# A change to a kernel

A Trainium2 kernel in raw Bass. Each change is traced through the code before it is run; then its result is given, and at the end why.

## The inputs

The reference program's inputs, by name, type and shape:

~~~text
x: float32 [2, 512, 128]
ctx_1024: float32 [2, 154, 128]
L0_xattn_sa_ln_g: float32 [128]
L0_xattn_sa_ln_b: float32 [128]
L0_xattn_sa_in_w: float32 [384, 128]
L0_xattn_sa_in_b: float32 [384]
L0_xattn_sa_out_w: float32 [128, 128]
L0_xattn_sa_out_b: float32 [128]
L0_xattn_ca_q_ln_g: float32 [128]
L0_xattn_ca_q_ln_b: float32 [128]
L0_xattn_ca_kv_ln_g: float32 [128]
L0_xattn_ca_kv_ln_b: float32 [128]
L0_xattn_ca_in_w: float32 [384, 128]
L0_xattn_ca_in_b: float32 [384]
L0_xattn_ca_out_w: float32 [128, 128]
L0_xattn_ca_out_b: float32 [128]
L0_xattn_moe_ln_g: float32 [128]
L0_xattn_moe_ln_b: float32 [128]
L0_xattn_router_w: float32 [8, 128]
L0_xattn_router_b: float32 [8]
L0_xattn_e_fc1_w: float32 [8, 512, 128]
L0_xattn_e_fc1_b: float32 [8, 512]
L0_xattn_e_fc2_w: float32 [8, 128, 512]
L0_xattn_e_fc2_b: float32 [8, 128]
~~~

## The kernel

This version passes the check below. Parts that the changes do not touch are left out, as marked.

~~~python
from contextlib import ExitStack
import concourse.bass as bass
from concourse import mybir
F32 = mybir.dt.float32
F32R = mybir.dt.float32r
BF16 = mybir.dt.bfloat16
I32 = mybir.dt.int32
U32 = mybir.dt.uint32
ALU = mybir.AluOpType
ACT = mybir.ActivationFunctionType
AX = mybir.AxisListType
P = 128
B, S, D = 2, 512, 128
T = 154
H, DH = 16, 8
E, FF = 8, 512
EPS = 1e-5
QT = S // P
FC = FF // P
TB = T - P
G = H // 4
SCALE = float(DH) ** -0.5
Q_PARTS = (0, 0, 1)
K_PARTS = (0, 1, 0)
PRODUCTS = 3
SELF_MAX_ROW = 3
CROSS_MAX_ROW = 11
# ... lines 28 to 30 left out
C_ROUTER = C_FC1_B + E * FC
C_REP_B = C_ROUTER + E
C_REP_LOW_B = C_REP_B + 2 * G
C_LOW = C_REP_LOW_B + 2 * G
C_CROSS = C_LOW + 2
N_COLS = C_CROSS + 1
R_SA_OUT, R_CA_OUT, R_ROUTER = 0, D, 2 * D
N_ROWS = 2 * D + E
SLOTS = 3
REGIONS = 4
PICKS = 2
PLACES = PICKS * S
TILES = PLACES // P
CELLS = TILES + E - 1
DIGITS = 8
WORDS = 2
BITS = 3
FF_BITS, P_BITS, FC_BITS = FF.bit_length() - 1, P.bit_length() - 1, FC.bit_length() - 1
ROW = D + 2
WIDTH = (D, ROW)
HIDDEN = 3
STAGES = 3
OUT_BUFS = 8
SELF_MAX = B * G * 8
SELF_SCORES = B * G * 8
SELF_PV = B * G * 4
WARM_UP = 14
ORDER_OF_STEPS = """
# ... lines 59 to 76 left out
    q:3 scores:67 pv:33 pv:32 oc:8 scores:73 scores:69 oT:10 pv:34 scores:74 pv:35 oT:8 oc:9 scores:75 pv:38-39
    oc:11 oT:9 oT:11 max:86 max:84 osT:2 max:85 max:87 proj:2 neg:13 max:81 max:94 ln:4 mT:13 max:80 max:82-83 hat:4
    scores:81 max:93 scores:79 neg:12 max:95 hT:4 max:92 max:90 mT:12 max:89 router:0 neg:15 max:88 max:91 mT:15
    gates:0 neg:14 scores:80 pv:43 scores:76 pv:42 mT:14 oc:13 scores:87 scores:86 scores:85 place:0 pv:47
    scores:77-78 pv:46 oc:15 gT:0 scores:82 pv:40 oT:13 pv:41 oc:12 scores:84 oT:15 scores:83 scat:0 pv:45 oT:12
    pv:44 oc:14 oT:14 loadx:0 osT:3 proj:3 ln:5 regs:0 stage:0-2 xT:0-1 e1:0-2 hat:5 hT:5 stage:3 e2:0-1 e1:3
    router:1 stage:4-5 e2:2 gates:1 e1:4 stage:6 e1:5 stage:7 e2:3-4 stage:8 place:1 est:0 e1:6 est:1-2 e1:7 est:3
    e2:5 stage:9 e1:8 b2:0 stage:10 e2:6 regs:1 est:4 e2:7 e1:9-10 scat:1 e2:8 stage:11-12 est:5 e2:9 e1:11 e2:10
    est:6 e1:12 e2:11 stage:13 e1:13 est:7 stage:14 e2:12 loadx:1 xT:2 stage:15 est:8 e1:14 est:9 xT:3 e2:13-14
    e1:15 stage:16 est:10 stage:17 est:11-12 e1:16 est:13 stage:18 est:14 pick:0-7 e1:17 e2:15-16 stage:19-20 e1:18 e2:17
    est:15 e1:19 e2:18 e1:20 e2:19 stage:21-22 egat:0 stage:23 e1:21 stage:24 e1:22 stage:25 e2:20 e1:23 est:16
    e2:21 stage:26 est:17 e1:24 est:18 e2:22 est:19 e2:23 est:20 e1:25 e2:24 store:0 e1:26 est:21-22 e2:25 stage:27
    e1:27 e2:26 est:23 stage:28 est:24-26 e1:28 e2:27 stage:29 e1:29 e2:28 est:27-28 e2:29 gT:1 est:29 b2:1 egat:1
    store:1
"""
def make_plan():
    plan = []
    for word in ORDER_OF_STEPS.split():
        kind, _, numbers = word.partition(":")
        first, _, last = numbers.partition("-")
        plan.extend((kind, n) for n in range(int(first), int(last or first) + 1))
    return plan
PLAN = make_plan()
ORDER = {step: sum(s[0] == step[0] for s in PLAN[:n]) for n, step in enumerate(PLAN)}
MISC_KINDS = ("hT", "q", "k", "v", "ctx_T", "ctx_k", "ctx_vA", "ctx_vB", "mT", "oT", "osT", "proj", "router", "gT", "b2", "place",
              "xT")
MISC_USE = {step: n for n, step in enumerate(s for s in PLAN if s[0] in MISC_KINDS)}
def group_of_max(n):
    return n // 8 if n < SELF_MAX else B * G + (n - SELF_MAX) // 4
def maxima_of(g):
    return range(8 * g, 8 * g + 8) if g < B * G else range(SELF_MAX + 4 * (g - B * G), SELF_MAX + 4 * (g - B * G) + 4)
def quad_of_scores(n):
    return n // 8 if n < SELF_SCORES else B * G + (n - SELF_SCORES) // 3
def pv_of_scores(n):
    if n < SELF_SCORES:
        return n // 2
    c, i = (n - SELF_SCORES) // 3, (n - SELF_SCORES) % 3
    return SELF_PV + 2 * c + i // 2
def scores_of_pv(m):
    return [n for n in range(SELF_SCORES + 3 * B * G) if pv_of_scores(n) == m]
def pvs_of_quad(q):
    return range(4 * q, 4 * q + 4) if q < B * G else range(SELF_PV + 2 * (q - B * G), SELF_PV + 2 * (q - B * G) + 2)
def quad_of_pv(m):
    return m // 4 if m < SELF_PV else B * G + (m - SELF_PV) // 2
def first_pv(q):
    return min(pvs_of_quad(q), key=lambda m: ORDER["pv", m])
def last_pv(q):
    return max(pvs_of_quad(q), key=lambda m: ORDER["pv", m])
def region(m):
    return 4 * (ORDER["pv", m] % REGIONS)
def number_slots():
    s_ring, m_ring, ring = {}, {}, []
    for step in PLAN:
        if step[0] in ("scores", "e1"):
            s_ring[step] = len(s_ring)
            ring.append(("s", s_ring[step]))
        elif step[0] in ("max", "qk0", "e2"):
            m_ring[step] = len(m_ring)
            ring.append(("m", m_ring[step]))
    return s_ring, m_ring, ring
S_RING, M_RING, RING = number_slots()
RING_PLACE = {use: n for n, use in enumerate(RING)}
def slot(engine, r):
    return RING_PLACE[engine, r] % SLOTS
def build(nc, x, ctx_in, w_in, w_rep, w_out, cols, rows, fc1_w, fc2_w, fc2_b, out, sorted_rows, expert_rows):
    ctx = ExitStack()
    with ctx:
        def sb(name, shape, dt=F32):
            return ctx.enter_context(nc.sbuf_tensor(name, shape, dt))
        def sem(name):
            return ctx.enter_context(nc.semaphore(name))
# ... lines 148 to 169 left out
        k_part = sb("k_part", [P, 2, S], F32R)
# ... lines 171 to 178 left out
        x_rows = sb("x_rows", [P, B, QT, ROW])
# ... lines 180 to 182 left out
        hT = sb("hT", [P, 2, S])
# ... lines 184 to 187 left out
        oT = sb("oT", [P, S])
# ... lines 189 to 202 left out
        fc1_stage = sb("fc1_stage", [P, STAGES, FF])
        hidden = sb("hidden", [P, 2 * FC, S])
        xT = sb("xT", [P, B, TILES + 1, P])
        spare = hidden[:, HIDDEN:].rearrange("p c s -> p (c s)")
        xs = [spare[:, TILES * WIDTH[0] * b:TILES * (WIDTH[0] * b + WIDTH[b])].rearrange("p (t c) -> p t c", t=TILES)
              for b in range(B)]
        e_out = k_part[:, :, :].bitcast(F32).rearrange("p a (k d) -> p (a k) d", d=D)
        y_sb = q_part[:, :, :].bitcast(F32).rearrange("p a (k d) -> p (a k) d", d=D)
        upper = sb("upper", [P, P], BF16)
        count = sb("count", [P, 16], I32)
        count_f = sb("count_f", [P, 16])
        place = sb("place", [P, TILES + CELLS], I32)
# ... lines 215 to 223 left out
        experts_at = sb("experts_at", [1, B, WORDS], I32)
        at_all = sb("at_all", [P, QT, E])
        at_part = sb("at_part", [P, PICKS, QT, E])
        at_sum = sb("at_sum", [P, PICKS, QT])
        cell_at_part = sb("cell_at_part", [P, PICKS, QT, E])
        at = sb("at", [P, B, PICKS, QT], U32)
        cell_at = sb("cell_at", [P, PICKS, QT], U32)
        pick_gate = sb("pick_gate", [P, B, PICKS, QT])
        row_part = sb("row_part", [P, TILES, E])
        row_expert = sb("row_expert", [P, TILES])
        row_to = sb("row_to", [P, TILES])
# ... lines 235 to 238 left out
        ps_r = ctx.enter_context(nc.psum_tensor("ps_r", [P, SLOTS, 2, 512], F32))
        ps_o = ctx.enter_context(nc.psum_tensor("ps_o", [P, 512], F32))
        ps_x = ctx.enter_context(nc.psum_tensor("ps_x", [P, 512], F32))
# ... lines 242 to 252 left out
        misc_filled, misc_read = sem("misc_filled"), sem("misc_read")
# ... lines 254 to 256 left out
        q_moved = {n: sem(f"q_moved{n}") for n in (1, 2, 3)}
        k_moved, kc_moved = sem("k_moved"), sem("kc_moved")
        diag_ready, pairs_cleared, pairs_ready = sem("diag_ready"), sem("pairs_cleared"), sem("pairs_ready")
        m_filled, m_read = sem("m_filled"), sem("m_read")
        max_split, max_turned = sem("max_split"), sem("max_turned")
        max_moved = [sem(f"max_moved{i}") for i in range(2)]
# ... lines 263 to 265 left out
        o_normed, base_ready, mid_ready = sem("o_normed"), sem("base_ready"), sem("mid_ready")
        logits_shifted, logits_exped, gates_ready = sem("logits_shifted"), sem("logits_exped"), sem("gates_ready")
        counts_ready, upper_ready, chosen_ready = sem("counts_ready"), sem("upper_ready"), sem("chosen_ready")
        spare_ready = sem("spare_ready")
        cells_ready, placed, sent_to = sem("cells_ready"), sem("placed"), sem("sent_to")
        scattered = [sem(f"scattered{b}") for b in range(B)]
        xs_loaded = [[sem(f"xs_loaded{b}{h}") for h in range(2)] for b in range(B)]
        e_ready = sem("e_ready")
        staged = [sem(f"staged{k}") for k in range(STAGES)]
        e_sent = [sem(f"e_sent{k}") for k in range(OUT_BUFS)]
# ... lines 276 to 279 left out
        for step in PLAN:
# ... lines 281 to 284 left out
        def phase_input(p):
            return (x_sb, x_mid, x_out)[p // 2][:, p % 2]
        def product_rows(tile, r, offset, width):
            pitch = tile.shape[1] * tile.shape[2] * (tile.shape[3] if len(tile.shape) == 4 else 1)
            return bass.AP(tensor=tile, offset=r * pitch + offset, ap=[[4 * pitch, 4 * DH], [1, width]]).bitcast(F32)
        def max_row(row, b, g):
            pitch = B * G * S
            return bass.AP(tensor=q_tile, offset=row * pitch + (b * G + g) * S,
                           ap=[[32 * pitch, 4], [1, S]]).bitcast(F32)
        def sends(k, end):
            return sum(n % OUT_BUFS == k for n in range(CELLS, end))
        def load_words(engine, b):
            _, loaded = nc.values_load_multi_w_load_instructions(
                experts_at[0:1, b], engines=(engine,), min_val=0, max_val=(1 << BITS * DIGITS) - 1,
                skip_runtime_bounds_check_because="VectorE sums eight digits of three bits, each under E")
            return loaded
        def expert_times(words, i, bits):
            word, shift = words[i // DIGITS], BITS * (i % DIGITS) - bits
            if shift >= 0:
                return (word >> shift) & (E - 1 << bits)
            return (word & (E - 1 << BITS * (i % DIGITS))) * (1 << -shift)
        block = ctx.enter_context(nc.Block())
        @block.sync
        def _(sp):
# ... lines 309 to 318 left out
            for step in PLAN:
                kind, n = step
                if kind == "q":
# ... lines 322 to 324 left out
                    for g in range(G):
                        for r, part in enumerate(Q_PARTS):
                            sp.dma_start(product_rows(q_tile, r, (n % 2 * G + g) * S, S),
                                         q_part[32 * g:32 * g + 32, part, :].bitcast(F32)).then_inc(q_moved[n], 16)
                elif kind == "k":
                    sp.wait_ge(k_low, ORDER[step] + 1)
                    sp.wait_ge(k_cleared, 1)
                    for g in range(G):
                        for r, part in enumerate(K_PARTS):
                            sp.dma_start(product_rows(k_tile, r, (n * G + g) * S, S),
                                         k_part[32 * g:32 * g + 32, part, :].bitcast(F32)).then_inc(k_moved, 16)
                elif kind == "ctx_k":
                    sp.wait_ge(k_low, 2)
                    sp.wait_ge(kc_cleared, 2)
                    for g in range(G):
                        for r, part in enumerate(K_PARTS):
                            sp.dma_start(product_rows(kc_tile, r, g * B * T, B * T),
                                         k_part[32 * g:32 * g + 32, part, 0:B * T].bitcast(F32)).then_inc(kc_moved, 16)
                elif kind == "mT":
                    o = ORDER[step]
# ... lines 345 to 347 left out
                    for part in range(2):
                        sp.dma_start(max_row(row + 4 * part, b, g),
                                     max_rows[16 * part:16 * part + 16, o % 2]).then_inc(max_moved[o % 2], 16)
                elif kind == "load_fc":
                    if ORDER[step] == 0:
                        sp.wait_ge(m_read, max(M_RING["qk0", g] for g in range(G)) + 1)
                    sp.dma_start(fc2_sb[:, n], fc2_w[:, n]).then_inc(fc_loaded, 16)
                elif kind == "loadx":
                    sp.wait_ge(scattered[n], 16 * PICKS * QT)
                    for h in range(2):
                        sp.dma_start(xs[n][:, 4 * h:4 * h + 4],
                                     sorted_rows[n].rearrange("(t p) c -> p t c", p=P)[:, 4 * h:4 * h + 4]) \
                            .then_inc(xs_loaded[n][h], 16)
                elif kind == "regs":
                    sp.wait_ge(cells_ready, n + 1)
                    words_of[n] = load_words(mybir.EngineType.SP, n)
                    weights_from[n * CELLS] = nc.sync.compute_val(expert_times(words_of[n], 0, FF_BITS))
                elif kind == "stage":
                    if n >= STAGES:
                        sp.wait_ge(s_filled, S_RING["e1", n - STAGES] + 1)
                    sp.dma_start(fc1_stage[:, n % STAGES],
                                 fc1_w.rearrange("d e f -> d (e f)")[:, bass.ds(weights_from[n], FF)]) \
# ... lines 370 to 391 left out
        def _(pool):
            steps = [0]
            def link(ins):
                steps[0] += 1
                ins.then_inc(pool_chain, 1)
                pool.wait_ge(pool_chain, steps[0])
# ... lines 398 to 402 left out
            def clear(part):
# ... lines 404 to 408 left out
                elif part == 2:
# ... lines 410 to 412 left out
                    nc.gpsimd.tensor_scalar(kc_tile[:, :, :], kc_tile[:, :, :].bitcast(F32),
                                            cols_sb[:, C_CROSS:C_CROSS + 1], None, ALU.add).then_inc(kc_cleared, 1)
                    pool.wait_ge(kc_cleared, 2)
                    nc.gpsimd.memset(kc_diag[:, :, :, :].bitcast(F32), 0.0).then_inc(diag_cleared, 1)
                    nc.gpsimd.memset(kc_pairs[:, :, :, :].bitcast(F32), 0.0).then_inc(pairs_cleared, 1)
                else:
# ... lines 419 to 430 left out
                    nc.gpsimd.affine_select(out=upper[:, :], in_=upper[:, :], compare_op=ALU.is_gt, fill=0.0, base=0,
                                            pattern=[[1, P]], channel_multiplier=-1).then_inc(upper_ready, 1)
                    pool.wait_ge(upper_ready, 1)
                    nc.gpsimd.memset(xT[:, :, TILES], 0.0).then_inc(spare_ready, 1)
                    nc.gpsimd.iota(count[:, :], pattern=[[1, 16]], base=0, channel_multiplier=0)
                    link(nc.gpsimd.iota(place[:, :], pattern=[[P, TILES + CELLS]], base=0, channel_multiplier=1))
                    nc.gpsimd.memset(cell_expert[:, CELLS:], 0.0)
                    for i in range(DIGITS):
                        nc.gpsimd.memset(digit[:, :, i:i + 1], float(1 << BITS * i))
                    nc.gpsimd.tensor_copy(count_f[:, :], count[:, :])
                    link(nc.gpsimd.tensor_copy(place_f[:, :], place[:, :]))
                    for b in range(B):
                        ins = nc.gpsimd.tensor_copy(x_rows[:, b, :, D], place_f[:, 0:PICKS * QT:PICKS])
                    ins.then_inc(counts_ready, 1)
                    pool.wait_ge(counts_ready, 1)
            def inverse_std(out_, var, eps_out, size):
                link(nc.gpsimd.tensor_scalar(eps_out, var, EPS, None, ALU.add))
                return nc.gpsimd.tensor_tensor(out_, eps_out, power[0:size, 0:out_.shape[1]], ALU.pow)
            for step in PLAN:
                kind, n = step
                if kind == "ln":
                    pool.wait_ge(var_ready, norms["hat", n] + 1)
                    inverse_std(rstd[:, :], mean_var[:, :, 1], var_eps[:, :], P).then_inc(rstd_ready, 1)
                    pool.wait_ge(rstd_ready, norms["hat", n] + 1)
                elif kind == "ctx_ln":
                    pool.wait_ge(var_ready, norms["ctx_hat", 0] + 1)
# ... lines 457 to 460 left out
                elif kind == "clear":
                    if n == 0:
                        pool.wait_ge(hat_ready, QT * (ORDER["hat", 1] + 1))
                    clear(n)
                elif kind == "kc_diag":
                    pool.wait_ge(kc_moved, 16 * G * len(K_PARTS))
                    pool.wait_ge(diag_cleared, 1)
                    pool.wait_ge(pairs_cleared, 1)
                    for j in range(4):
                        rows_j = slice(32 * j, 32 * j + 32)
                        src = kc_tile[rows_j, :, :].bitcast(F32).rearrange("p g (b t) -> p b g t", b=B)[:, :, :, P:T]
                        nc.gpsimd.tensor_copy(kc_diag[rows_j, :, :, 32 * j:32 * j + TB], src).then_inc(diag_ready, 1)
                        src = kc_tile[rows_j, :, :].bitcast(F32).rearrange("p g (b t) -> p b g t", b=B)
                        nc.gpsimd.tensor_copy(kc_pairs[rows_j, :, :, j % 2 * T:j % 2 * T + T], src) \
                            .then_inc(pairs_ready, 1)
                        pool.wait_ge(diag_ready, j + 1)
                        pool.wait_ge(pairs_ready, j + 1)
                elif kind == "neg":
                    o = ORDER[step]
                    pool.wait_ge(m_read, max(M_RING["max", u] for u in maxima_of(n)) + 1)
                    if o >= 2:
                        pool.wait_ge(misc_filled, MISC_USE[next(s for s in PLAN if s[0] == "mT" and ORDER[s] == o - 2)] + 1)
                    link(nc.gpsimd.tensor_copy(max_part[:, o % 2, 0].bitcast(F32R), row_max[:, n]))
                    nc.gpsimd.tensor_tensor(max_part[:, o % 2, 1].bitcast(F32R), row_max[:, n], max_part[:, o % 2, 0],
                                            ALU.subtract).then_inc(max_split, 1)
                    pool.wait_ge(max_split, o + 1)
                elif kind == "scat":
                    pool.wait_ge(placed, n + 1)
                    for t in range(QT):
                        for k in range(PICKS):
                            nc.gpsimd.indirect_dma_start(
                                sorted_rows[n], bass.IndirectOffsetOnAxis(ap=at[:, n, k, t:t + 1], axis=0),
                                x_rows[:, n, t, 0:WIDTH[n]], None).then_inc(scattered[n], 16)
                elif kind == "pick":
                    t, k = n // PICKS, n % PICKS
                    if n == 0:
                        for buf in range(OUT_BUFS):
                            pool.wait_ge(cell_stored[buf], 16 * len(range(buf, CELLS, OUT_BUFS)))
                        pool.wait_ge(q_moved[3], 16 * G * len(Q_PARTS))
                    nc.gpsimd.indirect_dma_start(
                        y_sb[:, n], None, expert_rows[0],
                        bass.IndirectOffsetOnAxis(ap=cell_at[:, k, t:t + 1], axis=0)).then_inc(y_loaded[0][n // 4], 16)
                elif kind == "est" and n >= CELLS:
                    i = n - CELLS
# ... lines 505 to 507 left out
                    nc.gpsimd.indirect_dma_start(
                        expert_rows[1], bass.IndirectOffsetOnAxis(ap=to[:, i:i + 1], axis=0),
                        e_out[:, n % OUT_BUFS], None).then_inc(e_sent[n % OUT_BUFS], 16)
                elif kind == "osT":
                    b = n % B
# ... lines 513 to 515 left out
                    else:
                        pool.wait_ge(mid_ready, ORDER["proj", n - 2] + 1)
                    pool.wait_ge(rows_loaded, 16)
                    nc.gpsimd.tensor_tensor(dst[:, b], src[:, b],
# ... lines 520 to 524 left out
            def col(c, n=P):
                return cols_sb[0:n, c:c + 1]
# ... lines 527 to 625 left out
        def _(dve):
            steps = [0]
            def link(ins):
                steps[0] += 1
                ins.then_inc(dve_chain, 1)
                dve.wait_ge(dve_chain, steps[0])
            nc.vector.memset(ones_bf[:, :], 1.0).then_inc(ones_ready, 1)
            nc.vector.memset(ps_o[:, :], 0.0).then_inc(o_cleared, 1)
            for step in PLAN:
# ... lines 635 to 750 left out
                elif kind == "gates":
# ... lines 752 to 759 left out
                    link(nc.vector.tensor_reduce(rank[:, n], beats[:, :, :, :], AX.X, ALU.add))
                    nc.vector.tensor_scalar(chosen[:, n], rank[:, n], float(PICKS), None, ALU.is_lt).then_inc(chosen_ready, 1)
                    dve.wait_ge(logits_exped, ORDER[step] + 1)
                    link(nc.vector.scalar_tensor_tensor(out=kept[:, :, :], in0=rank[:, n], scalar=float(PICKS),
# ... lines 764 to 766 left out
                    nc.vector.tensor_tensor(gate[:, n], kept[:, :, :], grec[:, :].unsqueeze(2)
                                            .to_broadcast([P, QT, E]), ALU.mult).then_inc(gates_ready, 1)
                elif kind == "b2":
                    nc.vector.tensor_tensor(x_out[:, n], ps_x[:, :].rearrange("p (t d) -> p t d", t=QT), x_out[:, n],
                                            ALU.add).then_inc(misc_read, 1)
                elif kind == "place":
# ... lines 773 to 783 left out
                    link(ins)
                    expert = count_f[:, 0:E].unsqueeze(1).to_broadcast([P, QT, E])
                    if n == 0:
                        with nc.allow_low_precision(reason="sums of one whole number under 1024 and zeros"):
                            nc.vector.tensor_reduce(at[:, n], at_part[:, :, :, :], AX.X, ALU.add).then_inc(placed, 1)
                        link(nc.vector.scalar_tensor_tensor(out=at_all[:, :, :], in0=expert, scalar=float(P),
                                                            in1=at_all[:, :, :], op0=ALU.mult, op1=ALU.add))
                        for k in range(PICKS):
# ... lines 792 to 796 left out
                    else:
                        nc.vector.tensor_reduce(at_sum[:, :, :], at_part[:, :, :, :], AX.X, ALU.add)
                        link(nc.vector.scalar_tensor_tensor(out=at_all[:, :, :], in0=rank[:, n], scalar=0.0, in1=expert,
                                                            op0=ALU.is_equal, op1=ALU.mult))
                        nc.vector.tensor_copy(at[:, n], at_sum[:, :, :])
                        nc.vector.tensor_reduce(x_rows[:, n, :, D + 1], at_all[:, :, :], AX.X, ALU.add) \
                            .then_inc(placed, 1)
                    link(nc.vector.scalar_tensor_tensor(out=first_cell[:, :], in0=begin[:, n], scalar=1.0 / P,
                                                        in1=count_f[:, 0:E], op0=ALU.mult, op1=ALU.add))
# ... lines 806 to 813 left out
                    with nc.allow_low_precision(reason="sums of eight digits are whole numbers under 2 ** 24"):
                        nc.vector.tensor_reduce(experts_at[:, n], digit_part[:, :, :], AX.X, ALU.add) \
                            .then_inc(cells_ready, 1)
                    dve.wait_ge(gates_ready, ORDER["gates", n] + 1)
                    for k in range(PICKS):
                        ins = nc.vector.scalar_tensor_tensor(out=at_part[:, k], in0=rank[:, n], scalar=float(k),
                                                             in1=gate[:, n], op0=ALU.is_equal, op1=ALU.mult)
                    link(ins)
                    link(nc.vector.tensor_reduce(pick_gate[:, n], at_part[:, :, :, :], AX.X, ALU.add))
                elif kind == "xT":
                    b = n // 2
                    if n == 3:
                        for h in range(2):
                            dve.wait_ge(xs_loaded[b][h], 16)
                        rows_all = place_f[:, 0:TILES].unsqueeze(2).to_broadcast([P, TILES, E - 1])
                        link(nc.vector.tensor_tensor(row_part[:, :, 1:], rows_all,
                                                     begin[:, b, 1:].unsqueeze(1).to_broadcast([P, TILES, E - 1]),
                                                     ALU.is_ge))
                        link(nc.vector.tensor_reduce(row_expert[:, :], row_part[:, :, 1:], AX.X, ALU.add))
                        nc.vector.tensor_tensor(row_cell[:, :], row_expert[:, :], count_f[:, 0:TILES], ALU.add)
                        link(nc.vector.tensor_tensor(row_to[:, :], row_expert[:, :], xs[b][:, :, D + 1], ALU.not_equal))
                        link(nc.vector.scalar_tensor_tensor(out=row_to[:, :], in0=row_to[:, :], scalar=float(P),
                                                            in1=xs[b][:, :, D], op0=ALU.mult, op1=ALU.add))
                        link(nc.vector.tensor_scalar(row_to[:, :], row_to[:, :], place_f[:, TILES:TILES + 1], None,
                                                     ALU.subtract))
                        link(nc.vector.scalar_tensor_tensor(out=row_to[:, :], in0=row_cell[:, :], scalar=-float(P),
# ... lines 840 to 847 left out
                        link(nc.vector.tensor_reduce(to_sum[:, :], to_part[:, :, :], AX.X, ALU.add))
                        nc.vector.tensor_tensor(to[:, :], to_sum[:, :], place_f[:, TILES:], ALU.add).then_inc(sent_to, 1)
                elif kind == "e2":
                    r = M_RING[step]
                    if n == 0:
                        dve.wait_ge(kc_moved, 16 * G * len(K_PARTS))
                    if OUT_BUFS <= n < CELLS + OUT_BUFS:
                        dve.wait_ge(cell_stored[n % OUT_BUFS], 16 * (n // OUT_BUFS))
# ... lines 856 to 861 left out
                elif kind == "egat":
                    dve.wait_ge(misc_read, MISC_USE["b2", n] + 1)
                    for h in range(2):
                        dve.wait_ge(y_loaded[n][h], 64 if n == 0 else 16)
# ... lines 866 to 877 left out
        def _(pe):
# ... lines 879 to 882 left out
            def wait_for_slot(engine, r):
                place = RING_PLACE[engine, r]
                if place >= SLOTS:
                    before, last = RING[place - SLOTS]
                    pe.wait_ge(s_read if before == "s" else m_read, last + 1)
                return place % SLOTS
            def transposes(src, cols_of):
                for t in range(QT):
                    mm = nc.tensor.transpose(ps_x[0:cols_of, t * P:t * P + P], src(t), ident[:, :])
                return mm
            words_of, tile_from, weights_from = {}, {}, {}
            def find_tile(n):
                b, i = n // CELLS, n % CELLS
                tile_from[n] = nc.tensor.compute_val(nc.s_assert_within(
                    i * P - expert_times(words_of[b], i, P_BITS), 0, P * TILES,
                    skip_runtime_bounds_check_because="a cell has at most its own number of experts before it"))
            fc2_at = fc2_sb[:, :, :, :].rearrange("p e c d -> p (e c d)")
            misc_uses = 0
            for step in PLAN:
# ... lines 902 to 932 left out
                elif kind == "k":
                    pe.wait_ge(w_in_loaded, 16)
                    pe.wait_ge(misc_read, MISC_USE["hT", n] + 1)
                    mm = nc.tensor.matmul(ps_x[:, :], w_in_sb[:, 0, D:2 * D], hT[:, n], start=True, stop=True)
                elif kind == "v":
                    pe.wait_ge(w_in_loaded, 16)
                    pe.wait_ge(misc_read, MISC_USE["hT", n] + 1)
                    for c in range(QT):
                        mm = nc.tensor.matmul(ps_x[:, c * D:c * D + D], hT[:, n, c * P:c * P + P],
# ... lines 942 to 947 left out
                elif kind == "ctx_k":
                    pe.wait_ge(misc_read, MISC_USE["ctx_T", 0] + 1)
                    mm = nc.tensor.matmul(ps_x[:, 0:B * T], w_in_sb[:, 1, D:2 * D], ctxT[:, :], start=True, stop=True)
                elif kind == "ctx_vA":
                    pe.wait_ge(misc_read, MISC_USE["ctx_T", 0] + 1)
                    for b in range(B):
                        mm = nc.tensor.matmul(ps_x[:, b * D:b * D + D], ctxT[:, b * T:b * T + P],
                                              w_in_sb[:, 1, 2 * D:3 * D], start=True, stop=True)
                elif kind == "ctx_vB":
                    pe.wait_ge(misc_read, MISC_USE["ctx_T", 0] + 1)
                    for b in range(B):
                        for j in range(4):
# ... lines 960 to 962 left out
                elif kind == "max":
                    r, pair = M_RING[step], n % 2
                    if n < SELF_MAX:
                        b, g, t = n // 32, n % 32 // 8, n % 8 // 2
                        if b == 0:
                            pe.wait_ge(m_read, M_RING["qk0", g] + 1)
                        else:
                            pe.wait_ge(q_moved[1], 16 * G * len(Q_PARTS))
                            pe.wait_ge(k_moved, 16 * G * len(K_PARTS))
                        to = wait_for_slot("m", r)
                        for a in range(2):
# ... lines 974 to 977 left out
                    else:
                        m = n - SELF_MAX
                        b, g, t = m // 16, m % 16 // 4, m % 4
                        pe.wait_ge(q_moved[2 + b], 16 * G * len(Q_PARTS))
                        pe.wait_ge(pairs_ready, 4)
                        to = wait_for_slot("m", r)
                        for a in range(2):
                            rows_a = slice(64 * a, 64 * a + 64)
# ... lines 986 to 994 left out
                elif kind == "scores":
                    r, qd = S_RING[step], quad_of_scores(n)
                    o = ORDER["mT", qd]
                    pe.wait_ge(max_moved[o % 2], 32 * (o // 2 + 1))
                    b, g = qd // G % B, qd % G
                    to = wait_for_slot("s", r)
                    if n >= SELF_SCORES and (n - SELF_SCORES) % 3 == 2:
                        pe.wait_ge(diag_ready, 4)
                        mm = nc.tensor.matmul(ps_r[:, to, 0], kc_diag[:, b, g, :], q_tile[:, b, g, :],
                                              start=True, stop=True)
                    else:
# ... lines 1006 to 1018 left out
                elif kind == "pv":
                    qd = quad_of_pv(n)
                    b, g = qd // G % B, qd % G
                    pe.wait_ge(s_read, max(S_RING["scores", u] for u in scores_of_pv(n)) + 1)
                    first, last = n == first_pv(qd), n == last_pv(qd)
                    if first:
                        if ORDER["oc", qd]:
                            pe.wait_ge(o_copied, ORDER["oc", qd])
                        else:
                            pe.wait_ge(o_cleared, 1)
                    if n < SELF_PV:
                        if first:
                            pe.wait_ge(misc_read, MISC_USE["v", b] + 1)
                            pe.wait_ge(v_cleared, 1)
                        c = n % 4
# ... lines 1034 to 1063 left out
                elif kind == "router":
                    pe.wait_ge(misc_read, MISC_USE["hT", 4 + n] + 1)
                    for t in range(QT):
                        mm = nc.tensor.matmul(ps_x[:, t * E:t * E + E], hT[:, n, t * P:t * P + P],
# ... lines 1068 to 1071 left out
                elif kind == "b2":
                    pe.wait_ge(fc2_b_loaded, 16)
                    pe.wait_ge(misc_read, MISC_USE["gT", n] + 1)
                    for t in range(QT):
                        mm = nc.tensor.matmul(ps_x[:, t * D:t * D + D], gateT[:, t * P:t * P + P], fc2_b_sb[:, :],
# ... lines 1077 to 1093 left out
                    find_tile(n * CELLS)
                elif kind == "xT":
                    b, half = n // 2, n % 2
                    pe.wait_ge(xs_loaded[b][half], 16)
                    mm = transposes(lambda t: xs[b][:, 4 * half + t, 0:D], P)
                elif kind == "e1":
                    b, i, r = n // CELLS, n % CELLS, S_RING[step]
                    pe.wait_ge(staged[n % STAGES], 16 * (n // STAGES + 1))
                    if i % 4 == 0 and i < TILES:
                        pe.wait_ge(misc_read, MISC_USE["xT", 2 * b + i // 4] + 1)
                    place_of = xT[:, b].rearrange("p t c -> p (t c)")[:, bass.ds(tile_from[n], P)]
                    to_slot = wait_for_slot("s", r)
# ... lines 1106 to 1116 left out
                elif kind == "e2":
                    r = M_RING[step]
                    if n == 0:
                        pe.wait_ge(fc_loaded, 16 * E)
                    pe.wait_ge(s_read, S_RING["e1", n] + 1)
                    to_slot = wait_for_slot("m", r)
                    for c in range(FC):
# ... lines 1124 to 1130 left out
def kernel(x, ctx_1024, L0_xattn_sa_ln_g, L0_xattn_sa_ln_b, L0_xattn_sa_in_w, L0_xattn_sa_in_b, L0_xattn_sa_out_w,
# ... lines 1132 to 1139 left out
    def w_in(a):
        return np.asarray(a).T
    def b_in(a):
        a = np.asarray(a)
        return [a[0:D], a[D:2 * D], a[2 * D:]]
    def in_place(a, parts, ones=0.0):
        a = np.asarray(a).reshape(G, 4, DH, -1)
        out = np.zeros((G, 4, DH, 4, a.shape[-1]), a.dtype)
        for r in parts:
            out[:, :, :, r] = a
        out[:, :, :, PRODUCTS] = ones
        return out.reshape(G, P, -1)
# ... lines 1152 to 1156 left out
    cross = np.where(np.arange(P) % 32 % 16 // 8 * (np.arange(P) % 4 == PRODUCTS) * (np.arange(P) % 32 < 16), -1.0, 0.0).astype(sa_w.dtype)
# ... lines 1158 to 1177 left out
    nc = bacc.Bacc("TRN2", target_bir_lowering=False, num_devices=1)
    args = [nc.dram_tensor(k, a.shape, mb.dt.from_np(a.dtype), kind="ExternalInput").ap() for k, a in arrays.items()]
    out = nc.dram_tensor("out", (B, S, D), F32, kind="ExternalOutput").ap()
    sorted_rows = [nc.dram_tensor(f"sorted_rows{b}", (PLACES, WIDTH[b]), F32, kind="Internal").ap() for b in range(B)]
    expert_rows = [nc.dram_tensor(f"expert_rows{b}", (b * PLACES + CELLS * P, D), F32, kind="Internal").ap() for b in range(B)]
    build(nc, *args, out, sorted_rows, expert_rows)
    result = run_bass_kernel_spmd(nc, [arrays], core_ids=[0])
    return result.results[0]["out"]
~~~

## The check

Each version is built for the chip and then run in the instruction-level simulator with its race detector on. The run must end, and the outputs must be finite and agree with the reference within bounds. A version can fail by a data race, a semaphore race, a deadlock, NaN or inf, wrong values, a read of memory that it has not written, or a refusal by the build. The simulator fills memory that was never written with NaN and refuses most reads of bytes that still belong to an earlier tile.

## Change 1, to the kernel above

~~~diff
--- before.py
+++ after.py
@@ -47,10 +47,10 @@
 BITS = 3
 FF_BITS, P_BITS, FC_BITS = FF.bit_length() - 1, P.bit_length() - 1, FC.bit_length() - 1
 ROW = D + 2
-WIDTH = (D, ROW)
 HIDDEN = 3
 STAGES = 3
 OUT_BUFS = 8
+AHEAD = 4 * P
 SELF_MAX = B * G * 8
 SELF_SCORES = B * G * 8
 SELF_PV = B * G * 4
@@ -77,17 +77,16 @@
     q:3 scores:67 pv:33 pv:32 oc:8 scores:73 scores:69 oT:10 pv:34 scores:74 pv:35 oT:8 oc:9 scores:75 pv:38-39
     oc:11 oT:9 oT:11 max:86 max:84 osT:2 max:85 max:87 proj:2 neg:13 max:81 max:94 ln:4 mT:13 max:80 max:82-83 hat:4
     scores:81 max:93 scores:79 neg:12 max:95 hT:4 max:92 max:90 mT:12 max:89 router:0 neg:15 max:88 max:91 mT:15
-    gates:0 neg:14 scores:80 pv:43 scores:76 pv:42 mT:14 oc:13 scores:87 scores:86 scores:85 place:0 pv:47
-    scores:77-78 pv:46 oc:15 gT:0 scores:82 pv:40 oT:13 pv:41 oc:12 scores:84 oT:15 scores:83 scat:0 pv:45 oT:12
-    pv:44 oc:14 oT:14 loadx:0 osT:3 proj:3 ln:5 regs:0 stage:0-2 xT:0-1 e1:0-2 hat:5 hT:5 stage:3 e2:0-1 e1:3
-    router:1 stage:4-5 e2:2 gates:1 e1:4 stage:6 e1:5 stage:7 e2:3-4 stage:8 place:1 est:0 e1:6 est:1-2 e1:7 est:3
-    e2:5 stage:9 e1:8 b2:0 stage:10 e2:6 regs:1 est:4 e2:7 e1:9-10 scat:1 e2:8 stage:11-12 est:5 e2:9 e1:11 e2:10
-    est:6 e1:12 e2:11 stage:13 e1:13 est:7 stage:14 e2:12 loadx:1 xT:2 stage:15 est:8 e1:14 est:9 xT:3 e2:13-14
-    e1:15 stage:16 est:10 stage:17 est:11-12 e1:16 est:13 stage:18 est:14 pick:0-7 e1:17 e2:15-16 stage:19-20 e1:18 e2:17
-    est:15 e1:19 e2:18 e1:20 e2:19 stage:21-22 egat:0 stage:23 e1:21 stage:24 e1:22 stage:25 e2:20 e1:23 est:16
-    e2:21 stage:26 est:17 e1:24 est:18 e2:22 est:19 e2:23 est:20 e1:25 e2:24 store:0 e1:26 est:21-22 e2:25 stage:27
-    e1:27 e2:26 est:23 stage:28 est:24-26 e1:28 e2:27 stage:29 e1:29 e2:28 est:27-28 e2:29 gT:1 est:29 b2:1 egat:1
-    store:1
+    gates:0 neg:14 scores:80 pv:43 scores:76 pv:42 mT:14 oc:13 scores:87 scores:86 scores:85 place:0 comes:0-7 pv:47
+    scores:77-78 pv:46 oc:15 gT:0 scores:82 pv:40 oT:13 pv:41 oc:12 scores:84 oT:15 scores:83 pv:45 oT:12 pv:44
+    oc:14 oT:14 osT:3 proj:3 ln:5 regs:0 stage:0-2 xT:0-1 e1:0-2 hat:5 hT:5 stage:3 e2:0-1 e1:3 router:1 stage:4-5
+    e2:2 gates:1 e1:4 stage:6 e1:5 stage:7 e2:3-4 stage:8 place:1 est:0 e1:6 est:1-2 e1:7 est:3 e2:5 stage:9 e1:8
+    b2:0 stage:10 e2:6 regs:1 est:4 e2:7 e1:9-10 scat:1 e2:8 stage:11-12 est:5 e2:9 e1:11 e2:10 est:6 e1:12 e2:11
+    stage:13 e1:13 est:7 stage:14 e2:12 loadx:1 xT:2 stage:15 est:8 e1:14 est:9 xT:3 e2:13-14 e1:15 stage:16 est:10
+    stage:17 est:11-12 e1:16 est:13 stage:18 est:14 pick:0-7 e1:17 e2:15-16 stage:19-20 e1:18 e2:17 est:15 e1:19
+    e2:18 e1:20 e2:19 stage:21-22 egat:0 stage:23 e1:21 stage:24 e1:22 stage:25 e2:20 e1:23 est:16 e2:21 stage:26
+    est:17 e1:24 est:18 e2:22 est:19 e2:23 est:20 e1:25 e2:24 store:0 e1:26 est:21-22 e2:25 stage:27 e1:27 e2:26
+    est:23 stage:28 est:24-26 e1:28 e2:27 stage:29 e1:29 e2:28 est:27-28 e2:29 gT:1 est:29 b2:1 egat:1 store:1
 """
 def make_plan():
     plan = []
@@ -135,6 +134,23 @@
             ring.append(("m", m_ring[step]))
     return s_ring, m_ring, ring
 S_RING, M_RING, RING = number_slots()
+def keys_of_max(n):
+    if n < SELF_MAX:
+        b, g = n // 32, n % 32 // 8
+        return (b, g), (b, "self")
+    b, g = (n - SELF_MAX) // 16, (n - SELF_MAX) % 16 // 4
+    return "cross", (b, "cross"), (b, "cross", g // 2)
+def keys_of_scores(n):
+    rest = n >= SELF_SCORES and (n - SELF_SCORES) % 3 == 2
+    return (quad_of_scores(n), "rest") if rest else (quad_of_scores(n),)
+def first_of(kind, keys):
+    first = {}
+    for step in PLAN:
+        if step[0] == kind:
+            for key in keys(step[1]):
+                first.setdefault(key, step)
+    return first
+FIRST_MAX, FIRST_SCORES = first_of("max", keys_of_max), first_of("scores", keys_of_scores)
 RING_PLACE = {use: n for n, use in enumerate(RING)}
 def slot(engine, r):
     return RING_PLACE[engine, r] % SLOTS
@@ -203,9 +219,7 @@
         fc1_stage = sb("fc1_stage", [P, STAGES, FF])
         hidden = sb("hidden", [P, 2 * FC, S])
         xT = sb("xT", [P, B, TILES + 1, P])
-        spare = hidden[:, HIDDEN:].rearrange("p c s -> p (c s)")
-        xs = [spare[:, TILES * WIDTH[0] * b:TILES * (WIDTH[0] * b + WIDTH[b])].rearrange("p (t c) -> p t c", t=TILES)
-              for b in range(B)]
+        xs = hidden[:, HIDDEN:].rearrange("p c s -> p (c s)")[:, 0:TILES * ROW].rearrange("p (t c) -> p t c", t=TILES)
         e_out = k_part[:, :, :].bitcast(F32).rearrange("p a (k d) -> p (a k) d", d=D)
         y_sb = q_part[:, :, :].bitcast(F32).rearrange("p a (k d) -> p (a k) d", d=D)
         upper = sb("upper", [P, P], BF16)
@@ -224,9 +238,12 @@
         experts_at = sb("experts_at", [1, B, WORDS], I32)
         at_all = sb("at_all", [P, QT, E])
         at_part = sb("at_part", [P, PICKS, QT, E])
-        at_sum = sb("at_sum", [P, PICKS, QT])
+        at_sum, at_0 = sb("at_sum", [P, PICKS, QT]), sb("at_0", [P, 2, PICKS, QT])
+        ahead, ahead_f = sb("ahead", [P, AHEAD], I32), sb("ahead_f", [P, AHEAD])
+        comes_sb = sb("comes_sb", [P, 2, AHEAD])
+        comes = [comes_sb[:, 0], comes_sb[:, 1], k_part[:, 0].bitcast(F32), k_part[:, 1].bitcast(F32)]
         cell_at_part = sb("cell_at_part", [P, PICKS, QT, E])
-        at = sb("at", [P, B, PICKS, QT], U32)
+        at = sb("at", [P, PICKS, QT], U32)
         cell_at = sb("cell_at", [P, PICKS, QT], U32)
         pick_gate = sb("pick_gate", [P, B, PICKS, QT])
         row_part = sb("row_part", [P, TILES, E])
@@ -266,10 +283,10 @@
         o_normed, base_ready, mid_ready = sem("o_normed"), sem("base_ready"), sem("mid_ready")
         logits_shifted, logits_exped, gates_ready = sem("logits_shifted"), sem("logits_exped"), sem("gates_ready")
         counts_ready, upper_ready, chosen_ready = sem("counts_ready"), sem("upper_ready"), sem("chosen_ready")
-        spare_ready = sem("spare_ready")
+        spare_ready, come_ready = sem("spare_ready"), sem("come_ready")
         cells_ready, placed, sent_to = sem("cells_ready"), sem("placed"), sem("sent_to")
-        scattered = [sem(f"scattered{b}") for b in range(B)]
-        xs_loaded = [[sem(f"xs_loaded{b}{h}") for h in range(2)] for b in range(B)]
+        scattered = sem("scattered")
+        xs_loaded = [sem(f"xs_loaded{h}") for h in range(2)]
         e_ready = sem("e_ready")
         staged = [sem(f"staged{k}") for k in range(STAGES)]
         e_sent = [sem(f"e_sent{k}") for k in range(OUT_BUFS)]
@@ -353,11 +370,11 @@
                         sp.wait_ge(m_read, max(M_RING["qk0", g] for g in range(G)) + 1)
                     sp.dma_start(fc2_sb[:, n], fc2_w[:, n]).then_inc(fc_loaded, 16)
                 elif kind == "loadx":
-                    sp.wait_ge(scattered[n], 16 * PICKS * QT)
+                    sp.wait_ge(scattered, 16 * PICKS * QT)
                     for h in range(2):
-                        sp.dma_start(xs[n][:, 4 * h:4 * h + 4],
-                                     sorted_rows[n].rearrange("(t p) c -> p t c", p=P)[:, 4 * h:4 * h + 4]) \
-                            .then_inc(xs_loaded[n][h], 16)
+                        sp.dma_start(xs[:, 4 * h:4 * h + 4],
+                                     sorted_rows.rearrange("(t p) c -> p t c", p=P)[:, 4 * h:4 * h + 4]) \
+                            .then_inc(xs_loaded[h], 16)
                 elif kind == "regs":
                     sp.wait_ge(cells_ready, n + 1)
                     words_of[n] = load_words(mybir.EngineType.SP, n)
@@ -433,11 +450,13 @@
                     pool.wait_ge(upper_ready, 1)
                     nc.gpsimd.memset(xT[:, :, TILES], 0.0).then_inc(spare_ready, 1)
                     nc.gpsimd.iota(count[:, :], pattern=[[1, 16]], base=0, channel_multiplier=0)
+                    nc.gpsimd.iota(ahead[:, :], pattern=[[1, AHEAD]], base=0, channel_multiplier=0)
                     link(nc.gpsimd.iota(place[:, :], pattern=[[P, TILES + CELLS]], base=0, channel_multiplier=1))
                     nc.gpsimd.memset(cell_expert[:, CELLS:], 0.0)
                     for i in range(DIGITS):
                         nc.gpsimd.memset(digit[:, :, i:i + 1], float(1 << BITS * i))
                     nc.gpsimd.tensor_copy(count_f[:, :], count[:, :])
+                    nc.gpsimd.tensor_copy(ahead_f[:, :], ahead[:, :])
                     link(nc.gpsimd.tensor_copy(place_f[:, :], place[:, :]))
                     for b in range(B):
                         ins = nc.gpsimd.tensor_copy(x_rows[:, b, :, D], place_f[:, 0:PICKS * QT:PICKS])
@@ -489,8 +508,8 @@
                     for t in range(QT):
                         for k in range(PICKS):
                             nc.gpsimd.indirect_dma_start(
-                                sorted_rows[n], bass.IndirectOffsetOnAxis(ap=at[:, n, k, t:t + 1], axis=0),
-                                x_rows[:, n, t, 0:WIDTH[n]], None).then_inc(scattered[n], 16)
+                                sorted_rows, bass.IndirectOffsetOnAxis(ap=at[:, k, t:t + 1], axis=0),
+                                x_rows[:, n, t], None).then_inc(scattered, 16)
                 elif kind == "pick":
                     t, k = n // PICKS, n % PICKS
                     if n == 0:
@@ -784,8 +803,7 @@
                     link(ins)
                     expert = count_f[:, 0:E].unsqueeze(1).to_broadcast([P, QT, E])
                     if n == 0:
-                        with nc.allow_low_precision(reason="sums of one whole number under 1024 and zeros"):
-                            nc.vector.tensor_reduce(at[:, n], at_part[:, :, :, :], AX.X, ALU.add).then_inc(placed, 1)
+                        nc.vector.tensor_reduce(at_0[:, 0], at_part[:, :, :, :], AX.X, ALU.add).then_inc(placed, 1)
                         link(nc.vector.scalar_tensor_tensor(out=at_all[:, :, :], in0=expert, scalar=float(P),
                                                             in1=at_all[:, :, :], op0=ALU.mult, op1=ALU.add))
                         for k in range(PICKS):
@@ -798,7 +816,7 @@
                         nc.vector.tensor_reduce(at_sum[:, :, :], at_part[:, :, :, :], AX.X, ALU.add)
                         link(nc.vector.scalar_tensor_tensor(out=at_all[:, :, :], in0=rank[:, n], scalar=0.0, in1=expert,
                                                             op0=ALU.is_equal, op1=ALU.mult))
-                        nc.vector.tensor_copy(at[:, n], at_sum[:, :, :])
+                        nc.vector.tensor_copy(at[:, :, :], at_sum[:, :, :])
                         nc.vector.tensor_reduce(x_rows[:, n, :, D + 1], at_all[:, :, :], AX.X, ALU.add) \
                             .then_inc(placed, 1)
                     link(nc.vector.scalar_tensor_tensor(out=first_cell[:, :], in0=begin[:, n], scalar=1.0 / P,
@@ -820,20 +838,32 @@
                                                              in1=gate[:, n], op0=ALU.is_equal, op1=ALU.mult)
                     link(ins)
                     link(nc.vector.tensor_reduce(pick_gate[:, n], at_part[:, :, :, :], AX.X, ALU.add))
+                elif kind == "comes":
+                    half, t = n // QT, n % QT
+                    if n == 0:
+                        dve.wait_ge(placed, 1)
+                        link(nc.vector.tensor_scalar(at_0[:, 1], at_0[:, 0], float(AHEAD), None, ALU.subtract))
+                    elif n == 2:
+                        dve.wait_ge(kc_moved, 16 * G * len(K_PARTS))
+                    elif n == QT:
+                        dve.wait_ge(misc_filled, MISC_USE["xT", 0] + 1)
+                    link(nc.vector.tensor_scalar(comes[t], ahead_f[:, :], at_0[:, half, 0, t:t + 1], None, ALU.is_equal))
+                    nc.vector.scalar_tensor_tensor(out=comes[t], in0=ahead_f[:, :], scalar=at_0[:, half, 1, t:t + 1],
+                                                   in1=comes[t], op0=ALU.is_equal, op1=ALU.add).then_inc(come_ready, 1)
                 elif kind == "xT":
                     b = n // 2
                     if n == 3:
                         for h in range(2):
-                            dve.wait_ge(xs_loaded[b][h], 16)
+                            dve.wait_ge(xs_loaded[h], 16)
                         rows_all = place_f[:, 0:TILES].unsqueeze(2).to_broadcast([P, TILES, E - 1])
                         link(nc.vector.tensor_tensor(row_part[:, :, 1:], rows_all,
                                                      begin[:, b, 1:].unsqueeze(1).to_broadcast([P, TILES, E - 1]),
                                                      ALU.is_ge))
                         link(nc.vector.tensor_reduce(row_expert[:, :], row_part[:, :, 1:], AX.X, ALU.add))
                         nc.vector.tensor_tensor(row_cell[:, :], row_expert[:, :], count_f[:, 0:TILES], ALU.add)
-                        link(nc.vector.tensor_tensor(row_to[:, :], row_expert[:, :], xs[b][:, :, D + 1], ALU.not_equal))
+                        link(nc.vector.tensor_tensor(row_to[:, :], row_expert[:, :], xs[:, :, D + 1], ALU.not_equal))
                         link(nc.vector.scalar_tensor_tensor(out=row_to[:, :], in0=row_to[:, :], scalar=float(P),
-                                                            in1=xs[b][:, :, D], op0=ALU.mult, op1=ALU.add))
+                                                            in1=xs[:, :, D], op0=ALU.mult, op1=ALU.add))
                         link(nc.vector.tensor_scalar(row_to[:, :], row_to[:, :], place_f[:, TILES:TILES + 1], None,
                                                      ALU.subtract))
                         link(nc.vector.scalar_tensor_tensor(out=row_to[:, :], in0=row_cell[:, :], scalar=-float(P),
@@ -964,9 +994,9 @@
                     r, pair = M_RING[step], n % 2
                     if n < SELF_MAX:
                         b, g, t = n // 32, n % 32 // 8, n % 8 // 2
-                        if b == 0:
+                        if b == 0 and step == FIRST_MAX[b, g]:
                             pe.wait_ge(m_read, M_RING["qk0", g] + 1)
-                        else:
+                        elif b == 1 and step == FIRST_MAX[b, "self"]:
                             pe.wait_ge(q_moved[1], 16 * G * len(Q_PARTS))
                             pe.wait_ge(k_moved, 16 * G * len(K_PARTS))
                         to = wait_for_slot("m", r)
@@ -978,8 +1008,10 @@
                     else:
                         m = n - SELF_MAX
                         b, g, t = m // 16, m % 16 // 4, m % 4
-                        pe.wait_ge(q_moved[2 + b], 16 * G * len(Q_PARTS))
-                        pe.wait_ge(pairs_ready, 4)
+                        if step == FIRST_MAX[b, "cross"]:
+                            pe.wait_ge(q_moved[2 + b], 16 * G * len(Q_PARTS))
+                        if step == FIRST_MAX["cross"]:
+                            pe.wait_ge(pairs_ready, 4)
                         to = wait_for_slot("m", r)
                         for a in range(2):
                             rows_a = slice(64 * a, 64 * a + 64)
@@ -995,11 +1027,13 @@
                 elif kind == "scores":
                     r, qd = S_RING[step], quad_of_scores(n)
                     o = ORDER["mT", qd]
-                    pe.wait_ge(max_moved[o % 2], 32 * (o // 2 + 1))
+                    if step == FIRST_SCORES[qd]:
+                        pe.wait_ge(max_moved[o % 2], 32 * (o // 2 + 1))
                     b, g = qd // G % B, qd % G
                     to = wait_for_slot("s", r)
                     if n >= SELF_SCORES and (n - SELF_SCORES) % 3 == 2:
-                        pe.wait_ge(diag_ready, 4)
+                        if step == FIRST_SCORES["rest"]:
+                            pe.wait_ge(diag_ready, 4)
                         mm = nc.tensor.matmul(ps_r[:, to, 0], kc_diag[:, b, g, :], q_tile[:, b, g, :],
                                               start=True, stop=True)
                     else:
@@ -1094,8 +1128,14 @@
                     find_tile(n * CELLS)
                 elif kind == "xT":
                     b, half = n // 2, n % 2
-                    pe.wait_ge(xs_loaded[b][half], 16)
-                    mm = transposes(lambda t: xs[b][:, 4 * half + t, 0:D], P)
+                    if b == 0:
+                        for t in range(QT):
+                            pe.wait_ge(come_ready, n * QT + t + 1)
+                            mm = nc.tensor.matmul(ps_x[:, 0:AHEAD], x_rows[:, b, t, 0:D], comes[t],
+                                                  start=t == 0, stop=t == QT - 1)
+                    else:
+                        pe.wait_ge(xs_loaded[half], 16)
+                        mm = transposes(lambda t: xs[:, 4 * half + t, 0:D], P)
                 elif kind == "e1":
                     b, i, r = n // CELLS, n % CELLS, S_RING[step]
                     pe.wait_ge(staged[n % STAGES], 16 * (n // STAGES + 1))
@@ -1178,7 +1218,7 @@
     nc = bacc.Bacc("TRN2", target_bir_lowering=False, num_devices=1)
     args = [nc.dram_tensor(k, a.shape, mb.dt.from_np(a.dtype), kind="ExternalInput").ap() for k, a in arrays.items()]
     out = nc.dram_tensor("out", (B, S, D), F32, kind="ExternalOutput").ap()
-    sorted_rows = [nc.dram_tensor(f"sorted_rows{b}", (PLACES, WIDTH[b]), F32, kind="Internal").ap() for b in range(B)]
+    sorted_rows = nc.dram_tensor("sorted_rows", (PLACES, ROW), F32, kind="Internal").ap()
     expert_rows = [nc.dram_tensor(f"expert_rows{b}", (b * PLACES + CELLS * P, D), F32, kind="Internal").ap() for b in range(B)]
     build(nc, *args, out, sorted_rows, expert_rows)
     result = run_bass_kernel_spmd(nc, [arrays], core_ids=[0])
~~~

### Trace

1. The diff in order.
- Constants: `WIDTH` goes and `AHEAD = 4 * P` = 512 arrives.
- Plan: `comes:0-7` is inserted after `place:0`; `scat:0` and `loadx:0` leave.
- New tables `FIRST_MAX` and `FIRST_SCORES`.
- SBUF: `xs` becomes one view of `hidden`; `at_0`, `ahead`, `ahead_f` and `comes_sb` are new. `comes[2]` and `comes[3]` alias the two halves of `k_part`. `at` loses its batch axis.
- Semaphores: `come_ready` is new; `scattered` and `xs_loaded` shrink.
- SP `loadx`, Pool `clear` and `scat`: indices change, and an `iota` and a copy are added.
- DVE: `place` writes `at_0`, there is a new `comes` branch, and `xT:3` reads the single `xs`.
- PE: waits in `max` and `scores` become conditional, and `xT:0-1` become matmuls into `ps_x`.
- Host: one `sorted_rows` of shape [1024, 130].

2. Plan tables. `ORDER` counts steps by kind, so dropping `scat:0` shifts only `scat` and `loadx`, and neither branch indexes by `ORDER`. `comes` is not in `MISC_KINDS`, so `MISC_USE` is unchanged, and the ring holds only `scores`, `e1`, `max`, `qk0` and `e2`.

3. Do the thinned waits lose an order? `keys_of_scores` returns `(quad_of_scores(n), "rest")` for a rest step, which is two keys: the quad and the string. Otherwise it returns the quad alone. Thus `FIRST_SCORES[qd]` is the earliest plan step of that quad, rest or not, and `FIRST_SCORES["rest"]` exists. PE walks the same plan, and its later instructions come after that wait. For `max`, `(b, g)`, `(b, "self")`, `"cross"` and `(b, "cross")` are all filled. Each omitted wait repeats a threshold already waited for on the same queue, and the semaphores only rise. Closed by `first.setdefault(key, step)`.

4. `xs`: `hidden[:, HIDDEN:]` holds 5 * 512 = 2560 words and `TILES * ROW` is 8 * 130 = 1040. The view fits, and only batch 1 uses it. `scattered` reaches 16 * 2 * 4 = 128 from `scat:1` alone, the same number that `loadx` waits for. `placed` is 1 after `place:0` and 2 after `place:1`, so `pool.wait_ge(placed, n + 1)` with n = 1 still works.

5. Who writes `ahead_f`? The Pool `iota` into `ahead` precedes the linked `place` iota, and the copy to `ahead_f` precedes the linked `place_f` copy; `counts_ready` follows. Each Q7 core serves its own sixteen partitions of these instructions, so no cross-core read arises here. The line where DVE waits `counts_ready` is left out; `count_f`, which DVE reads in the same `place:0`, is produced in the same stretch before the same signal.

6. One-hot arithmetic. At n = 0, `at_0[:, 1]` = `at_0[:, 0]` - 512. For half 0, `comes[t]` marks the columns equal to pick 0's place, then adds those equal to pick 1's. For half 1 the places 512 to 1023 map to 0 to 511. The matmul `x_rows[:, 0, t, 0:D]` (128 partitions, 128 columns) against `comes[t]` (128 by 512) gives [128, 512] in `ps_x`: one bank, four accumulating matmuls with `start=t == 0`. Each column receives one token's features, which is the transposed sorted row. The operands are fp32 in SBUF and the scalars are [P, 1] fp32: legal.

7. `k_part` aliasing. `comes:2` waits `kc_moved` for 16 * 4 * 3 = 192, every `ctx_k` read of `k_part`. Later `e2` writes `e_out` over it, but the `e2` matmul follows `xT:1` on PE, and matmuls complete in program order by the Trainium skill's TensorE page. The reads end first.

8. Reuse of `comes`: the second half rewrites the buffers of the first. The guard is `elif n == QT: dve.wait_ge(misc_filled, MISC_USE["xT", 0] + 1)`. It protects `comes[0]` to `comes[3]` from PE's reads in `xT:0`. Where does DVE execute it? The word `comes:0-7` puts all eight steps together, directly after `place:0` and before `pv:47`. PE's `xT:0` stands far later: after `pv:47`, `scores:77-78`, `pv:46`, `gT:0`, `oT:13`, `oT:15`, `oT:12`, `oT:14`, `osT:3` and `proj:3`.

9. Run it. DVE does `comes:0` to `comes:3`, so `come_ready` goes to 4. At `comes:4` DVE stops until `misc_filled` counts `xT:0`. DVE's queue is in order, and `for step in PLAN` has no second stream, so none of DVE's work later in the plan can run. `xT:0` itself needs `come_ready` of 1 to 4, which is available. The question is whether PE can reach `xT:0` without DVE.

10. What stands between? `proj:3` writes `ps_x`, and `xT:0` overwrites the same bank, so `proj:3` must be evacuated first. The general misc wait of PE and the `proj` reader are left out. Pool prepares the base in `osT` by `tensor_tensor(dst[:, b], src[:, b], ...`, with `base_ready` and `mid_ready` beside it. The projected rows then need a tensor-plus-tensor add from PSUM, as the printed `b2` does on `nc.vector`. Pool cannot read PSUM, and ScalarE's bias is one value per partition, by the Trainium skill's PSUM and ScalarE pages. So that add belongs to DVE, in a step after `comes:4`.

11. The cycle: DVE at `comes:4` needs `xT:0` on PE; PE at `xT:0` needs `ps_x` released by the DVE reader of `proj:3`; that reader is queued behind `comes:4`. The `oc` steps between may close it sooner: `pe.wait_ge(o_copied, ORDER["oc", qd])` gates the first `pv` of a quad, and `oc:15`, `oc:12` and `oc:14` also stand after `comes:0-7`. Which engine runs `oc` is left out, so that link is only possible. No timing opens the `proj` cycle, since every edge is program order or a semaphore.

12. Other places. SBUF grows by 2048 + 2048 + 4096 bytes and a little per partition; the total cannot be formed. `place:0` reduces to fp32 `at_0`, so no low-precision allowance is needed there. `place:1` copies fp32 `at_sum` into `at`, as before. Host `sorted_rows` is passed as one AP and used as one.

13. Weighing. Thinned waits, aliases and arithmetic close. The in-order DVE queue holding `comes:4` ahead of the `proj:3` evacuation does not close and stops the run on every schedule. The remaining uncertainty is the unseen engine of the `proj` reader. The forecast is a hang.

Verdict before the run: it deadlocks (chance of passing: 8 in 100).

### Result

The version deadlocked.

~~~text
DeadlockException: Deadlock detected!
simulate(): machine quiescent with 17 timeline(s) still parked — deadlock:
  core 0 I-1261: parked on SemWait { wait: SyncWait { sync_type: semaphore, id: 148, ant_name: Some("s_filled"), wait_mode: sem_ge_imm, wait_value: Some(88), wait_reg: None }, receive_overhead_ns: 4 }
  core 0 I-216: parked on SemWait { wait: SyncWait { sync_type: semaphore, id: 148, ant_name: Some("s_filled"), wait_mode: sem_ge_imm, wait_value: Some(89), wait_reg: None }, receive_overhead_ns: 0 }
  core 0 I-2834: parked on SemWait { wait: SyncWait { sync_type: semaphore, id: 123, ant_name: Some("misc_filled"), wait_mode: sem_ge_imm, wait_value: Some(59), wait_reg: None }, receive_overhead_ns: 7 }
  core 0 I-4290: parked on SemWait { wait: SyncWait { sync_type: semaphore, id: 124, ant_name: Some("misc_read"), wait_mode: sem_ge_imm, wait_value: Some(53), wait_reg: None }, receive_overhead_ns: 12 }
[cut]
~~~

## Trying a fix

Steps 8, 9 and 11 found this. `misc_filled` 59 is the threshold that `comes:4` takes from `xT:0`. The `misc_read` 53 line, likely PE's before `oT:15`, lacks the read of `oT:13`, earlier than step 11's `proj:3`. The list is cut. `comes:4-7` must follow `xT:0`.

~~~diff
--- before.py
+++ after.py
@@ -78,7 +78,7 @@
     oc:11 oT:9 oT:11 max:86 max:84 osT:2 max:85 max:87 proj:2 neg:13 max:81 max:94 ln:4 mT:13 max:80 max:82-83 hat:4
     scores:81 max:93 scores:79 neg:12 max:95 hT:4 max:92 max:90 mT:12 max:89 router:0 neg:15 max:88 max:91 mT:15
-    gates:0 neg:14 scores:80 pv:43 scores:76 pv:42 mT:14 oc:13 scores:87 scores:86 scores:85 place:0 comes:0-7 pv:47
+    gates:0 neg:14 scores:80 pv:43 scores:76 pv:42 mT:14 oc:13 scores:87 scores:86 scores:85 place:0 comes:0-3 pv:47
     scores:77-78 pv:46 oc:15 gT:0 scores:82 pv:40 oT:13 pv:41 oc:12 scores:84 oT:15 scores:83 pv:45 oT:12 pv:44
-    oc:14 oT:14 osT:3 proj:3 ln:5 regs:0 stage:0-2 xT:0-1 e1:0-2 hat:5 hT:5 stage:3 e2:0-1 e1:3 router:1 stage:4-5
+    oc:14 oT:14 osT:3 proj:3 ln:5 regs:0 stage:0-2 xT:0 comes:4-7 xT:1 e1:0-2 hat:5 hT:5 stage:3 e2:0-1 e1:3 router:1 stage:4-5
     e2:2 gates:1 e1:4 stage:6 e1:5 stage:7 e2:3-4 stage:8 place:1 est:0 e1:6 est:1-2 e1:7 est:3 e2:5 stage:9 e1:8
     b2:0 stage:10 e2:6 regs:1 est:4 e2:7 e1:9-10 scat:1 e2:8 stage:11-12 est:5 e2:9 e1:11 e2:10 est:6 e1:12 e2:11
~~~

DVE now finishes its work for `proj:3` before `comes:4` waits. `xT:0` needs only `come_ready` 1 to 4, from `comes:0-3`, and `xT:1` needs 5 to 8, from `comes:4-7`, so no cycle remains. `MISC_USE`, the ring and the space are unchanged. The risks are a race or wrong values in the new matmul path or in left-out lines that the deadlock hid; the printed orders and layouts agree, so passing is likely. Chance of passing: 82 in 100.

The patched version passed the check.

The pass confirms that moving `comes:4-7` ends the deadlock in the simulator; the patched version was not run on a chip. It is a cure: the wait remains, after the step it needs, and nothing of the change is given up. "`xT:0` needs only `come_ready` 1 to 4" is false: it also needs `ps_x` free.

## Why change 1 failed

The rule comes from the code: each engine runs its part of `PLAN` in order, so a wait whose signal depends on that engine's own later work never ends. Before the change, batch 0's rows came through `scat:0` and `loadx:0`, and there was no `comes` branch to hold DVE for `xT:0`. A chip would hang too, since the Trainium skill's hang page lists unsatisfiable waits as a cause.

The trace in hindsight. Steps 8 and 9 decided it.

Step 11 is likely false in where PE stops: "PE at `xT:0` needs `ps_x` released by the DVE reader of `proj:3`". With `s_filled` 88 missing, PE most likely stopped at `oT:15` (use 53); `proj:3` (use 57), which PE issues after the missing `scores:83`, was not issued. Step 13 repeats this with "ahead of the `proj:3` evacuation".

Step 10 inferred the `proj` reader's engine from the kind of add; step 11 left the engine of `oc` open, and both lines are left out. The closing link, the reader of `oT:13` together with PE's general wait on `misc_read`, is unprinted too, so that part of the cycle is inferred. The patched version's pass settles for the simulator the thinned waits, the `k_part` aliases and the one-hot arithmetic.

To carry over. When in-order engines walk a shared plan, place each step's wait against the plan position of the step that satisfies it, and do this for every step that one word of the plan expands into. Where the satisfying step comes later, ask whether it, or a step before it on its own queue, needs work that the waiting engine does only after the wait.
